# A change to a kernel

A Trainium2 kernel in Tile for eight cores. Each change is traced through the code before it is run; then its result is given, and at the end why.

## The inputs

From the reference program:

~~~python
kernel_name = 'mk_conv_preact_d2_conv_nchw128_485cb5'
~~~

The reference program's inputs, by name, type and shape, before any split over the cores:

~~~text
x: bfloat16 [16, 128, 128, 128]
L0_conv_w_in: bfloat16 [256, 128]
L0_conv_b_in: bfloat16 [256]
L0_conv_kg_w1: bfloat16 [256, 256]
L0_conv_kg_b1: bfloat16 [256]
L0_conv_kg_w2: bfloat16 [2304, 256]
L0_conv_kg_b2: bfloat16 [2304]
L0_conv_w_out: bfloat16 [128, 256]
L0_conv_b_out: bfloat16 [128]
L1_conv_freq_mask: bfloat16 [1, 128, 1, 1]
L1_conv_amp_w: bfloat16 [128, 128]
L1_conv_amp_b: bfloat16 [128]
L1_conv_phase_w: bfloat16 [128, 128]
L1_conv_phase_b: bfloat16 [128]
~~~

## The kernel

This version passes the check below. Parts that the changes do not touch are left out, as marked.

~~~python
import numpy as np
from concourse import mybir, bass
from concourse.libnrt import PhysicalAddress, get_dma_mask_from_physical
from concourse.replica_groups import logical_to_physical_core_id
BF = mybir.dt.bfloat16
F32 = mybir.dt.float32
AF = mybir.ActivationFunctionType
ALU = mybir.AluOpType
AX = mybir.AxisListType
ET = mybir.EngineType
NI, C, HID, NT = 16, 128, 256, 9
RPC, W = 16, 128
PX = RPC * W
NB, NU = 2, 12
GN_EPS = 1e-5
ALL8 = [list(range(8))]
BATCHES = [(0, 2), (2, 5), (5, 10), (10, 16)]
RING = 10
def input_shard_spec():
    return {}
def _constants():
    k = np.arange(128)
# ... lines 23 to 36 left out
                def val(h, w):
                    hh, ww = 16 * r + h + dy - 1, w + dx - 1
                    return 0.0 if (0 <= hh < 128 and 0 <= ww < 128) else -1.0
# ... lines 40 to 46 left out
def kernel(tc, ins, outs):
    nc = tc.nc
    ins = {k: v[tuple(slice(None) for _ in v.shape)] for k, v in ins.items()}
# ... lines 50 to 56 left out
    with ExitStack() as es:
        P = lambda name, bufs, **kw: es.enter_context(tc.tile_pool(name=name, bufs=bufs, **kw))
        cp = P("const", 1)
        wk = P("work", 2)
        sm = P("small", 2)
        pc = P("pc", 5, space=bass.MemoryType.PSUM)
        po = P("po", 2, space=bass.MemoryType.PSUM)
        ps = P("ps", 1, space=bass.MemoryType.PSUM)
        dp = P("dram", 1, space=bass.MemoryType.DRAM)
        def small(shape, dt, name, tag=None, bufs=None):
            kw = {} if bufs is None else {"bufs": bufs}
            return sm.tile(shape, dt, name=name, tag=tag or name, **kw)
        def psmall(name):
            return ps.tile([128, 512], F32, name=name, tag="ps")
        E_TOP, E_BOT = ((pid + 7) % 8) * RPC + RPC - 1, ((pid + 1) % 8) * RPC
        xt = {}
        def load_x(i, eng, halo=True):
            xt[i] = cp.tile([128, 18, W], BF, name=f"x{i}", tag="xr", bufs=RING)
            eng.dma_start(out=xt[i][:, 1:17, :], in_=x[i, :, bass.ds(pid * RPC, RPC), :])
            if halo:
                load_halo(i, eng)
        def load_halo(i, eng):
            eng.dma_start(out=xt[i][:, 0, :], in_=x[i, :, bass.ds(E_TOP, 1), :].rearrange("c h w -> c (h w)"))
            eng.dma_start(out=xt[i][:, 17, :], in_=x[i, :, bass.ds(E_BOT, 1), :].rearrange("c h w -> c (h w)"))
        def where(i):
            for bi, (a, b) in enumerate(BATCHES):
                if a <= i < b:
                    return bi, i - a
        lst = [small([128, b - a, 3], F32, f"lst{a}", tag=f"lst{a}", bufs=1) for a, b in BATCHES]
        def xflat(i):
            return xt[i][:, 1:17, :].rearrange("p h w -> p (h w)")
        def stat_sum(i):
            bi, j = where(i)
            junk = wk.tile([128, PX], BF, name=f"jk{i}", tag="e")[:] if i < 2 else xflat(i)
            nc.vector.tensor_scalar(out=junk, in0=xflat(i), scalar1=1.0, scalar2=0.0, op0=ALU.mult, op1=ALU.add, accum_out=lst[bi][:, j, 0:1])
            tick()
        def stat_sq(i, k, dve=False):
            bi, j = where(i)
            v = xflat(i)[:, k * 1024:(k + 1) * 1024]
            acc_ = lst[bi][:, j, 1 + k:2 + k]
            if dve:
                junk = wk.tile([128, PX], BF, name=f"jk{i}_{k}", tag="e")
                nc.vector.scalar_tensor_tensor(out=junk[:, 0:1024], in0=v, scalar=1.0, in1=v, op0=ALU.mult, op1=ALU.mult, accum_out=acc_)
            else:
                junk = wk.tile([128, 1024], BF, name=f"ja{i}_{k}", tag="jq", bufs=1)
                nc.scalar.activation(out=junk[:], in_=v, func=AF.Square, accum_out=acc_)
        batch_ev = {}
        def batch_exchange(bi):
            a, b = BATCHES[bi]
            n = b - a
            every = small([128, 8, n, 3], F32, f"ev_b{bi}", tag="ev", bufs=1)
            with tc.collective(replica_groups=ALL8, shared_outs=[every[:]], sems=1) as cc:
                cc.remote_dma_broadcast_einops(every[:].rearrange("p r n k -> p r (n k)"), lst[bi][:].rearrange("p n k -> p (n k)"), remote_sem=cc.sems[0], repeat="R p f -> S p R f")
                cc.wait_inc(cc.sems[0], 16, acquire=[every[:]])
            batch_ev[bi] = every
# ... lines 112 to 115 left out
        def defer(k, f):
            due.setdefault(clock[0] + k, []).append(f)
        def next_slot():
            clock[0] += 1
            for f in due.pop(clock[0], []):
                f()
        def tick():
            while chains:
                if next(chains[0], "end") != "end":
                    return
                chains.pop(0)
        def finish_chains():
            while chains:
                tick()
        def drain():
            while due:
                next_slot()
            finish_chains()
        def rsqrt_of_var(y, g0, g1, name, n):
            v = small([128, n, 1], F32, f"v_{name}", tag=f"v{n}")
            t = small([128, n, 1], F32, f"rt_{name}", tag=f"rt{n}")
            nc.vector.tensor_tensor(out=v[:], in0=g0, in1=g0, op=ALU.mult)
            yield
            nc.vector.tensor_tensor(out=v[:], in0=g1, in1=v[:], op=ALU.subtract)
            yield
            nc.vector.tensor_scalar(out=v[:], in0=v[:], scalar1=0.0, scalar2=GN_EPS, op0=ALU.max, op1=ALU.add)
            yield
            nc.vector.tensor_scalar(out=t[:].bitcast(I32), in0=v[:].bitcast(I32), scalar1=1, scalar2=None, op0=ALU.logical_shift_right)
            yield
            nc.vector.tensor_scalar(out=y[:].bitcast(I32), in0=t[:].bitcast(I32), scalar1=-1.0, scalar2=float(0x5F3759DF), op0=ALU.mult, op1=ALU.add)
            yield
            for _ in range(2):
                nc.vector.tensor_tensor(out=t[:], in0=y[:], in1=y[:], op=ALU.mult)
                yield
                nc.vector.scalar_tensor_tensor(out=t[:], in0=t[:], scalar=-0.5, in1=v[:], op0=ALU.mult, op1=ALU.mult)
                yield
                nc.vector.scalar_tensor_tensor(out=y[:], in0=t[:], scalar=1.5, in1=y[:], op0=ALU.add, op1=ALU.mult)
                yield
        man = es.enter_context(tc.manual_schedule(engines={ET.PE, ET.Activation, ET.DVE, ET.Pool, ET.SP}))
        load_x(0, nc.sync, halo=False)
        load_x(1, nc.sync, halo=False)
        base = cp.tile([128, 4, 128], F32, name="base")
        nc.scalar.dma_start(out=base[:], in_=base_d[:, :, :])
        win = wk.tile([128, 2, C], BF, name="win", tag="yb0")
        nc.scalar.dma_start(out=win[:], in_=ins["L0_conv_w_in"].rearrange("(h o) c -> o h c", h=2))
        w1 = wk.tile([128, 2, HID], BF, name="w1", tag="yb0")
        nc.scalar.dma_start(out=w1[:], in_=ins["L0_conv_kg_w1"].rearrange("(h o) c -> o h c", h=2))
        w2 = []
        for h in range(2):
            w2.append(wk.tile([128, NT, HID], BF, name=f"w2_{h}", tag="wt"))
            nc.sync.dma_start(out=w2[h][:], in_=ins["L0_conv_kg_w2"].rearrange("(h o t) j -> o h t j", h=2, t=NT)[:, h])
        vec = cp.tile([128, 8], BF, name="vec")
        for j, (nm, n) in enumerate([("L0_conv_b_in", 2), ("L0_conv_kg_b1", 2)]):
            nc.scalar.dma_start(out=vec[:, 2 * j:2 * j + 2], in_=ins[nm].rearrange("(h p) -> p h", h=2))
        binr = cp.tile([16, HID], BF, name="binr")
        nc.gpsimd.dma_start(out=binr[:], in_=ins["L0_conv_b_in"].rearrange("(a n) -> a n", a=1).broadcast_to((16, HID)))
        def load_b2(name, eng):
            t = small([16, 2304], BF, f"b2r_{name}", tag="bk", bufs=1)
            eng.dma_start(out=t[:], in_=ins["L0_conv_kg_b2"].rearrange("(a n) -> a n", a=1).broadcast_to((16, 2304)))
            return t
        b2r0 = load_b2("b0", nc.gpsimd)
        load_halo(0, nc.sync)
        border_f = wk.tile([128, 284], F32, name="border_f", tag="x1", bufs=3)
        nc.sync.dma_start(out=border_f[:], in_=border_d[bass.ds(pid, 1), :, :].rearrange("a p f -> p (a f)"))
        mask = cp.tile([128, 2], F32, name="mask")
        nc.sync.dma_start(out=mask[:], in_=mask_d[bass.ds(pid, 1), :, :].rearrange("a p f -> p (a f)"))
        for j, nm in enumerate(["L0_conv_b_out", "L1_conv_amp_b", "L1_conv_phase_b"]):
            nc.sync.dma_start(out=vec[:, 4 + j:5 + j], in_=ins[nm].rearrange("(p a) -> p a", a=1))
        nc.sync.dma_start(out=vec[:, 7:8], in_=ins["L1_conv_freq_mask"].rearrange("a c b d -> c (a b d)"))
        wout = wk.tile([128, 2, HID], BF, name="wout", tag="x1", bufs=3)
        nc.sync.dma_start(out=wout[:, 0, :], in_=ins["L0_conv_w_out"])
        nc.sync.dma_start(out=wout[:, 1, 0:128], in_=ins["L1_conv_amp_w"])
        nc.sync.dma_start(out=wout[:, 1, 128:256], in_=ins["L1_conv_phase_w"])
        ones = cp.tile([128, 128], BF, name="ones")
        nc.vector.memset(ones[:], 1.0)
        warm = small([128, 1], F32, "warm", bufs=1)
        nc.scalar.activation(out=warm[:], in_=ones[:, 0:1], func=AF.Mish)
        bkT = [cp.tile([128, HID], BF, name=f"bkT{j}") for j in range(3)]
        for j in range(3):
            nc.vector.memset(bkT[j][:], 0.0)
        identb = cp.tile([128, 128], BF, name="identb")
        nc.vector.tensor_copy(out=identb[:], in_=base[:, 3, :])
        def transpose_blocks(dst, blocks, name, eng):
            pt = pc.tile([128, 4, 128], BF, name=name, tag="pc")
            n = len(blocks)
            for j in range(n):
                nc.tensor.transpose(pt[:, j, :], blocks[j], identb[:])
            if eng is nc.scalar:
                nc.scalar.copy(out=dst, in_=pt[:, 0:n, :])
            else:
                nc.vector.tensor_copy(out=dst, in_=pt[:, 0:n, :])
        winT = cp.tile([128, 2, 128], BF, name="winT")
        winS = cp.tile([128, 2, HID], BF, name="winS")
        w1T = cp.tile([128, 4, 128], BF, name="w1T")
        w2T = cp.tile([128, 36, 128], BF, name="w2T")
        woutT = cp.tile([128, 2, 128], BF, name="woutT")
# ... lines 212 to 226 left out
        w2v = w2T[:].rearrange("p (h jh t) o -> p jh t h o", jh=2, t=NT)
        for k in range(2):
            nc.gpsimd.tensor_scalar(out=winS[:, k, :], in0=winT[:].rearrange("p h o -> p (h o)"), scalar1=1.0 - 0.5 * k, scalar2=None, op0=ALU.mult)
        vf = cp.tile([128, 8], F32, name="vf")
        nc.vector.tensor_copy(out=vf[:], in_=vec[:])
        border = cp.tile([128, 284], BF, name="border")
        nc.vector.tensor_copy(out=border[:], in_=border_f[:])
        s_all = cp.tile([128, NI], F32, name="s_all")
        kd = {bi: dp.tile([b - a, NU, HID], BF, name=f"kd{a}") for bi, (a, b) in enumerate(BATCHES) if bi}
        bkd = {bi: dp.tile([b - a, NT, HID], BF, name=f"bkd{a}") for bi, (a, b) in enumerate(BATCHES) if bi}
        bps = {}
        def hidden(bi):
            a, b = BATCHES[bi]
            n = b - a
            nm = f"b{bi}"
            every = batch_ev[bi]
            pg = psmall(f"pg_{nm}")
            nc.tensor.matmul(pg[:, 0:24 * n], lhsT=base[:, 2, :], rhs=every[:].rearrange("p r n k -> p (r n k)"), start=True, stop=True)
            red = small([128, n, 1], F32, f"red_{nm}", tag=f"red{n}")
            nc.vector.tensor_reduce(out=red[:, :, 0], in_=every[:, :, :, 0].rearrange("p r n -> p n r"), axis=AX.X, op=ALU.add)
            g = small([128, n, 3], F32, f"g_{nm}", tag=f"g{n}")
            nc.vector.tensor_reduce(out=g[:], in_=pg[:, 0:24 * n].rearrange("p (r n k) -> p n k r", r=8, k=3), axis=AX.X, op=ALU.add)
            nc.vector.tensor_tensor(out=g[:, :, 1:2], in0=g[:, :, 1:2], in1=g[:, :, 2:3], op=ALU.add)
            s = small([128, n, 1], F32, f"s_{nm}", tag=f"s{n}")
            if bi == 0:
                for _ in rsqrt_of_var(s, g[:, :, 0:1], g[:, :, 1:2], nm, n):
                    pass
            else:
                chains.append(rsqrt_of_var(s, g[:, :, 0:1], g[:, :, 1:2], nm, n))
                for _ in range(3):
                    yield
                finish_chains()
            zf = small([128, n, 1], F32, f"zf_{nm}", tag=f"zf{n}")
            nc.vector.scalar_tensor_tensor(out=zf[:], in0=red[:], scalar=1.0 / (8 * PX), in1=g[:, :, 0:1], op0=ALU.mult, op1=ALU.subtract)
            z = small([128, n, 1], BF, f"z_{nm}", tag=f"z{n}")
            nc.vector.tensor_tensor(out=z[:], in0=zf[:], in1=s[:], op=ALU.mult)
            yield
            pp = psmall(f"pp_{nm}")
            for h in range(2):
                nc.tensor.matmul(pp[:, h * n:(h + 1) * n], lhsT=winT[:, h, :], rhs=z[:, :, 0], start=True, stop=True)
            pooled = small([128, 2, n], BF, f"pl_{nm}", tag=f"pl{n}")
            for h in range(2):
                nc.vector.tensor_scalar(out=pooled[:, h, :], in0=pp[:, h * n:(h + 1) * n], scalar1=vf[:, h:h + 1], scalar2=None, op0=ALU.add)
            zm = small([128, n, 1], BF, f"zm_{nm}", tag=f"zm{n}")
            nc.vector.scalar_tensor_tensor(out=zm[:], in0=g[:, :, 0:1], scalar=-1.0, in1=s[:], op0=ALU.mult, op1=ALU.mult)
            nc.vector.tensor_copy(out=s_all[:, a:b], in_=s[:, :, 0])
            yield
            ph = psmall(f"ph_{nm}")
            for oh in range(2):
                for jh in range(2):
                    nc.tensor.matmul(ph[:, oh * n:(oh + 1) * n], lhsT=w1T[:, jh * 2 + oh, :], rhs=pooled[:, jh, :], start=(jh == 0), stop=(jh == 1))
            yield ph, zm
        def shifted_bias(bi, zm):
            n = BATCHES[bi][1] - BATCHES[bi][0]
            pb = psmall(f"pb_b{bi}")
            nc.tensor.matmul(pb[0:n, 0:HID], lhsT=zm[:, :, 0], rhs=winT[:].rearrange("p h o -> p (h o)"), start=True, stop=True)
            bp = small([16, HID], BF, f"bp_b{bi}", tag="bp", bufs=1)
            nc.vector.tensor_tensor(out=bp[0:n, :], in0=pb[0:n, 0:HID], in1=binr[0:n, :], op=ALU.add)
            bps[bi] = bp
        def batch(bi):
            a, b = BATCHES[bi]
            n = b - a
            nm = f"b{bi}"
            for r in hidden(bi):
                if r is None:
                    yield
            ph, zm = r
            hcx = small([128, 2, n], BF, f"hcx_{nm}", tag=f"hcx{n}")
            for h in range(2):
                nc.vector.tensor_scalar(out=hcx[:, h, :], in0=ph[:, h * n:(h + 1) * n], scalar1=vf[:, 2 + h:3 + h], scalar2=0.0, op0=ALU.add, op1=ALU.max)
            b2r = b2r0 if bi == 1 else load_b2(nm, nc.gpsimd)
            yield
            shifted_bias(bi, zm)
            yield
            ksb = small([16, NU, HID], BF, f"ksb_{nm}", tag="ksb", bufs=1)
            b2v = b2r[0:1, :].rearrange("p (o t) -> p t o", t=NT)
            for t0 in range(0, NT, 2):
                nt = min(2, NT - t0)
                pk = psmall(f"pk_{nm}_{t0}")
                nc.tensor.matmul(pk[0:n, 0:nt * HID], lhsT=ones[0:1, 0:n], rhs=b2v[:, t0:t0 + nt, :], start=True, stop=False)
                for jh in range(2):
                    nc.tensor.matmul(pk[0:n, 0:nt * HID], lhsT=hcx[:, jh, :], rhs=w2v[:, jh, t0:t0 + nt], start=False, stop=(jh == 1))
                o = t0 if t0 < 6 else t0 + 3
                nc.scalar.copy(out=ksb[0:n, o:o + nt, :], in_=pk[0:n, 0:nt * HID].rearrange("p (t o) -> p t o", t=nt))
                yield
            bk = small([16, NT, HID], BF, f"bk_{nm}", tag="bk", bufs=1)
            for q, o in enumerate((0, 3, 9)):
                nc.gpsimd.tensor_tensor(out=bk[0:n, 3 * q:3 * q + 3], in0=ksb[0:n, o:o + 3], in1=bps[bi][0:n, :].rearrange("p (a o) -> p a o", a=1).broadcast_to((n, 3, HID)), op=ALU.mult)
                yield
            nc.sync.dma_start(out=bkd[bi][:], in_=bk[0:n, :, :])
            for _ in winograd(ksb[0:n], nm):
                yield
            nc.sync.dma_start(out=kd[bi][:], in_=ksb[0:n])
            yield
        def winograd(k, nm):
            n = k.shape[0]
            e02 = small([128, 3, HID], BF, f"e02_{nm}", tag="e02", bufs=1)
            nc.vector.tensor_tensor(out=e02[0:n], in0=k[:, 0:3], in1=k[:, 9:12], op=ALU.add)
            yield
            nc.vector.tensor_tensor(out=k[:, 6:9], in0=e02[0:n], in1=k[:, 3:6], op=ALU.subtract)
            yield
            nc.vector.tensor_tensor(out=k[:, 3:6], in0=e02[0:n], in1=k[:, 3:6], op=ALU.add)
        kbs = {}
        b2d = b2r0[0:1, :].rearrange("p (o t) -> p t o", t=NT)
        def kernel_bias(pts, k, t0, nt):
            nc.tensor.matmul(pts[k][:, 0:nt * HID], lhsT=ones[0:1, :], rhs=b2d[:, t0:t0 + nt, :], start=True, stop=False)
        def direct(i, hb, pts=None, tap_engines="vvvvv"):
            kb = kbs[i] = wk.tile([128, NU, HID], BF, name=f"kb{i}", tag="kb", bufs=1)
            for k, t0 in enumerate(range(0, NT, 2)):
                nt = min(2, NT - t0)
                if pts is None:
                    pt = psmall(f"pk{i}_{t0}")
                    kernel_bias([pt], 0, t0, nt)
                else:
                    pt = pts[k]
                for jh in range(2):
                    nc.tensor.matmul(pt[:, 0:nt * HID], lhsT=hb[:, jh, :], rhs=w2v[:, jh, t0:t0 + nt], start=False, stop=(jh == 1))
                o = t0 if t0 < 6 else t0 + 3
                src = pt[:, 0:nt * HID].rearrange("p (t o) -> p t o", t=nt)
                if tap_engines[k] == "v":
                    nc.vector.tensor_copy(out=kb[:, o:o + nt], in_=src)
                else:
                    nc.scalar.copy(out=kb[:, o:o + nt], in_=src)
                yield
            bk = small([16, NT, HID], BF, f"bk{i}", tag="ksb", bufs=1)
            bpv = bps[0][0:2, :].rearrange("p (a o) -> p a o", a=1).broadcast_to((2, 3, HID))
            wg = winograd(kb[:], f"d{i}")
            eng = nc.gpsimd if i else nc.vector
            def shifted(o):
                eng.tensor_tensor(out=bk[0:2, min(o, 6):min(o, 6) + 3, :], in0=kb[0:2, o:o + 3], in1=bpv, op=ALU.mult)
            next(wg)
            shifted(3)
            if i:
                yield
            for _ in wg:
                if i:
                    yield
            if i == 0:
                part = weight_tensor(0)
            for o in (0, 9):
                shifted(o)
            nc.sync.dma_start(out=bkT[i][0:NT, :], in_=bk[i:i + 1, :, :])
            if i == 0:
                weight_part(0, *part, slice(128, 256))
            yield
        wts, biases = {}, {}
        def load_kernels(i):
            bi, j = where(i)
            kbs[i] = wk.tile([128, NU, HID], BF, name=f"kb{i}", tag="kb", bufs=1)
            nc.gpsimd.dma_start(out=kbs[i][:], in_=kd[bi][j:j + 1].broadcast_to((128, NU, HID)))
            nc.gpsimd.dma_start(out=bkT[i % 3][0:NT, :], in_=bkd[bi][j])
        def weight_tensor(i):
            kb = kbs[i]
            ws = wk.tile([128, 2, HID], BF, name=f"ws{i}", tag="ws")
            nc.vector.tensor_scalar(out=ws[:], in0=winS[:], scalar1=s_all[:, i:i + 1], scalar2=None, op0=ALU.mult)
            wt = wts[i] = wk.tile([128, NU, HID], BF, name=f"wt{i}", tag="wt")
            weight_part(i, kb, ws, slice(0, 128) if i == 0 else slice(0, 256))
            return kb, ws
        def weight_part(i, kb, ws, sl):
            eng = nc.vector if i in (0, 1, 2, 3, 5, 6, 10) else nc.gpsimd
            n = sl.stop - sl.start
            for k in range(2):
                v = lambda t: t[:, :, sl].rearrange("p (u x) o -> p u x o", x=3)[:, 1:3] if k == 0 else t[:, :, sl].rearrange("p (u x) o -> p u x o", x=3)[:, 0:4:3]
                eng.tensor_tensor(out=v(wts[i]), in0=v(kb), in1=ws[:, 1 - k, sl].rearrange("p (a b o) -> p a b o", a=1, b=1).broadcast_to((128, 2, 3, n)), op=ALU.mult)
            tick()
        def weight_bias(i):
            pbias = psmall(f"pbias{i}")
            for h in range(2):
                nc.tensor.matmul(pbias[:, h:h + 1], lhsT=bkT[i % 3][:, h * 128:(h + 1) * 128], rhs=ones[:, 0:1], start=True, stop=True)
            bias = biases[i] = small([128, 2], F32, f"bias{i}", tag="bias", bufs=4)
            nc.vector.tensor_copy(out=bias[:], in_=pbias[:, 0:2])
            tick()
        ds = {}
        def xform_tiles(i):
            if i not in ds:
                ds[i] = (wk.tile([128, 16, W], BF, name=f"e{i}", tag="e"), wk.tile([128, 2, 8, W], BF, name=f"d{i}", tag="d"))
        def xform_e(i, half):
            xform_tiles(i)
            if half == 0:
                nc.vector.tensor_scalar(out=xt[i][:, 0, :], in0=xt[i][:, 0, :], scalar1=mask[:, 0:1], scalar2=None, op0=ALU.mult)
            else:
                nc.vector.tensor_scalar(out=xt[i][:, 17, :], in0=xt[i][:, 17, :], scalar1=mask[:, 1:2], scalar2=None, op0=ALU.mult)
            a = 8 * half
            nc.vector.tensor_tensor(out=ds[i][0][:, a:a + 8, :], in0=xt[i][:, a:a + 8, :], in1=xt[i][:, a + 2:a + 10, :], op=ALU.subtract)
            tick()
        def xform_d(i, u, eng):
            xform_tiles(i)
            eng.tensor_tensor(out=ds[i][1][:, u], in0=xt[i][:, 2:17:2, :], in1=xt[i][:, 1:16:2, :], op=ALU.subtract if u else ALU.add)
        hs = {}
        pend = []
        def flush_mish():
            while pend:
                i, b, h, yb = pend.pop()
                nc.scalar.activation(out=yb[:], in_=yb[:], func=AF.Mish, bias=biases[i][:, h:h + 1], scale=1.0)
                hs[i, b, h] = yb
        def output_row(yb, u, pt, sd):
            if u == 0:
                nc.vector.tensor_tensor(out=yb[:, 0:8:2, :], in0=pt[:], in1=sd[u][:], op=ALU.add)
            else:
                nc.vector.tensor_tensor(out=yb[:, 1:8:2, :], in0=sd[u][:], in1=pt[:], op=ALU.subtract)
            tick()
        def conv(i, b, h, fill=()):
            wt, (de, d12) = wts[i], ds[i]
            rows = {0: de[:, 8 * b:8 * b + 8:2, :], 3: de[:, 8 * b + 1:8 * b + 8:2, :], 1: d12[:, 0, 4 * b:4 * b + 4, :], 2: d12[:, 1, 4 * b:4 * b + 4, :]}
            hsl = slice(h * 128, (h + 1) * 128)
            yb = wk.tile([128, 8, W], BF, name=f"yb{i}_{b}_{h}", tag=f"yb{h}")
            bkt = bkT[i % 3][:, hsl]
            m = {}
            for n, u in enumerate((1, 2, 0, 3)):
                next_slot()
                pt = pc.tile([128, 4, W], F32, name=f"pc{i}_{b}_{h}_{u}", tag="pc")
                last = 2 if u in (1, 2) else None
                for k, dx in enumerate((1, 0, 2)):
                    lo, hi = max(0, 1 - dx), W - max(0, dx - 1)
                    nc.tensor.matmul(pt[:, :, lo:hi], lhsT=wt[:, u * 3 + dx, hsl], rhs=rows[u][:, :, lo + dx - 1:hi + dx - 1], start=(k == 0), stop=(k == last))
                if u in (1, 2):
                    m[u] = wk.tile([128, 4, W], BF, name=f"m{i}_{b}_{h}_{u}", tag=f"m{u}")
                    nc.scalar.copy(out=m[u][:], in_=pt[:])
                else:
                    par = 0 if u == 0 else 1
                    if u == 0 and b == 0:
                        nc.tensor.matmul(pt[:, 0, 1:W - 1], lhsT=bkt, rhs=border[:, 32:158], start=False, stop=False)
                    if u == 3 and b == NB - 1:
                        nc.tensor.matmul(pt[:, 3, 1:W - 1], lhsT=bkt, rhs=border[:, 158:284], start=False, stop=False)
                    nc.tensor.matmul(pt[:, :, 0:W:W - 1], lhsT=bkt, rhs=border[:, b * 16 + par * 8:b * 16 + par * 8 + 8].rearrange("p (a b) -> p a b", a=4), start=False, stop=True)
                    defer(1, lambda u=u, pt=pt: output_row(yb, u, pt, sd))
                if u == 0:
                    flush_mish()
                    sd = {0: wk.tile([128, 4, W], BF, name=f"s{i}_{b}_{h}", tag="s"), 3: wk.tile([128, 4, W], BF, name=f"t{i}_{b}_{h}", tag="t")}
                    nc.vector.tensor_tensor(out=sd[0][:], in0=m[1][:], in1=m[2][:], op=ALU.add)
                    tick()
                    nc.vector.tensor_tensor(out=sd[3][:], in0=m[1][:], in1=m[2][:], op=ALU.subtract)
                    tick()
                for f in fill[n]:
                    f()
            pend.append((i, b, h, yb))
        x1s, acc = {}, {}
        def outproj(i, b, j):
            if b == 0 and j == 0:
                x1s[i] = wk.tile([128, PX], BF, name=f"x1_{i}", tag="x1", bufs=3)
                acc[i] = small([128, 2, 4], F32, f"acc{i}", tag="acc", bufs=4)
            q = 2 * b + j
            pt = po.tile([128, 512], F32, name=f"po{i}_{q}", tag="po")
# ... lines 470 to 472 left out
            def residual():
                nc.vector.scalar_tensor_tensor(out=x1, in0=pt[:], scalar=vf[:, 4:5], in1=xt[i][:, 1 + 4 * q:5 + 4 * q, :].rearrange("p a b -> p (a b)"), op0=ALU.add, op1=ALU.add, accum_out=acc[i][:, 0, q:q + 1])
                tick()
            def square():
                junk = wk.tile([128, 512], BF, name=f"jq{i}_{q}", tag="jq", bufs=1)
                nc.scalar.activation(out=junk[:], in_=x1, func=AF.Square, accum_out=acc[i][:, 1, q:q + 1])
# ... lines 479 to 482 left out
            def __init__(self, i):
                self.i = i
                self.every = small([128, 8, 2, 4], F32, f"evg{i}", tag="evg", bufs=3)
                self.cm = tc.collective(replica_groups=ALL8, shared_outs=[self.every[:]], sems=1)
                self.cc = self.cm.__enter__()
            def run(self):
                cc, i, every = self.cc, self.i, self.every
                cc.remote_dma_broadcast_einops(every[:].rearrange("p r k q -> p r (k q)"), acc[i][:].rearrange("p k q -> p (k q)"), remote_sem=cc.sems[0], repeat="R p f -> S p R f")
                cc.wait_inc(cc.sems[0], 16, acquire=[every[:]])
                evs[i] = every
                self.cm.__exit__(None, None, None)
        class Output:
            def __init__(self, j):
                self.j, self.np = j, 4
                self.rv = [wk.tile([128, 7, PX // 2], BF, name=f"rv{j}_{b}", tag="recv", bufs=3) for b in range(NB)]
                self.cm = tc.collective(replica_groups=ALL8, shared_outs=[t[:] for t in self.rv], sems=self.np, stream="out", alternate_barrier_sems=True)
                self.cc = self.cm.__enter__()
# ... lines 500 to 535 left out
        def prep1(i):
            chains.append(prep_chain(i))
        def prep2(i):
            finish_chains()
            m1, sm_ = l1[i]
            pb = psmall(f"pb1_{i}")
            nc.tensor.matmul(pb[:, 0:1], lhsT=mT[:], rhs=sm_[:], start=True, stop=True)
            b1 = small([128, 1], F32, f"b1_{i}", tag="b1", bufs=3)
            l1[i] = (m1, b1)
            nc.vector.tensor_tensor(out=b1[:], in0=c1[:], in1=pb[:, 0:1], op=ALU.subtract)
        def layer1(i, q):
            m1, b1 = l1[i]
            x1 = x1s[i][:, q * 512:(q + 1) * 512]
            pt = po.tile([128, 512], F32, name=f"pl{i}_{q}", tag="po")
            nc.tensor.matmul(pt[:], lhsT=m1[:], rhs=x1, start=True, stop=True)
            r = wk.tile([128, 512], BF, name=f"r{i}_{q}", tag="r", bufs=3)
            def add():
                nc.vector.tensor_tensor(out=x1, in0=r[:], in1=x1, op=ALU.add)
                tick()
            defer(1, lambda: nc.scalar.activation(out=r[:], in_=pt[:], func=AF.Relu, bias=b1[:], scale=1.0))
            defer(2, add)
        mT = cp.tile([128, 128], F32, name="mT")
        c1 = cp.tile([128, 1], F32, name="c1")
        def static_l1():
            fm = cp.tile([128, 1], F32, name="fm")
            nc.vector.tensor_scalar(out=fm[:], in0=vf[:, 7:8], scalar1=1.0 / 128, scalar2=None, op0=ALU.mult)
            awpf = wk.tile([128, 4, 128], F32, name="awpf", tag="x1", bufs=3)
            nc.scalar.copy(out=awpf[:, 0:2, :], in_=wout[:, 1, :].rearrange("p (a n) -> p a n", a=2))
            t1 = awpf[:, 2:4, :]
            transpose_blocks(woutT[:], [wout[:, 0, h * 128:(h + 1) * 128] for h in range(2)], "twout", nc.scalar)
            yield
            pm = psmall("pm1")
            for a in range(2):
                nc.tensor.matmul(pm[:, a * 128:(a + 1) * 128], lhsT=awpf[:, a, :], rhs=base[:, a, :], start=True, stop=True)
            nc.scalar.activation(out=t1.rearrange("p a n -> p (a n)"), in_=pm[:, 0:256], func=AF.Copy, scale=fm[:, 0:1])
            yield
            pm = psmall("pm2")
            for a in range(2):
                nc.tensor.matmul(pm[:, 0:128], lhsT=base[:, a, :], rhs=t1[:, a, :], start=(a == 0), stop=(a == 1))
            nc.scalar.copy(out=mT[:], in_=pm[:, 0:128])
            abpb = cp.tile([128, 2], F32, name="abpb")
            nc.vector.tensor_scalar(out=abpb[:, 0:1], in0=vf[:, 5:6], scalar1=1.0 / 128, scalar2=None, op0=ALU.mult)
            nc.vector.tensor_scalar(out=abpb[:, 1:2], in0=vf[:, 6:7], scalar1=-1.0 / 128, scalar2=None, op0=ALU.mult)
            yield
            pm = psmall("pm3")
            for a in range(2):
                nc.tensor.matmul(pm[:, 0:1], lhsT=base[:, a, :], rhs=abpb[:, a:a + 1], start=(a == 0), stop=(a == 1))
            nc.vector.tensor_copy(out=c1[:], in_=pm[:, 0:1])
            yield
        F = lambda f, *a: (lambda: f(*a))
        xform_d(0, 0, nc.gpsimd)
        xform_d(0, 1, nc.gpsimd)
        pts = [pc.tile([128, 512], F32, name=f"pk0_{k}", tag="pc") for k in range(5)]
        for k, t0 in enumerate(range(0, NT, 2)):
            kernel_bias(pts, k, t0, min(2, NT - t0))
        for i in range(2, 5):
            for k in range(2):
                stat_sq(i, k)
        for r in hidden(0):
            pass
        ph, zm = r
        hb = []
        for img in range(2):
            hb.append(cp.tile([128, 2, 128], BF, name=f"hb{img}"))
            for h in range(2):
                nc.vector.tensor_scalar(out=hb[img][:, h, :], in0=ph[:, 2 * h + img:2 * h + img + 1].broadcast_to((128, 128)), scalar1=vf[:, 2 + h:3 + h], scalar2=0.0, op0=ALU.add, op1=ALU.max)
        shifted_bias(0, zm)
        xform_e(0, 0)
        xform_e(0, 1)
        for i in range(2, 5):
            stat_sum(i)
        for _ in direct(0, hb[0], pts, "sssss"):
            pass
        gathers = {}
        def open_stats(i):
            gathers[i] = Gather(i)
        def exchange_stats(i):
            gathers[i].run()
        def send(i):
            Output(i).send(x1s[i])
        from collections import defaultdict
        plan = [defaultdict(list) for _ in range(NI)]
        def put(i, s, *fs):
            if i < NI:
                plan[i][s].extend(fs)
        def put_steps(i, s, make, n):
            box = []
            def step():
                if not box:
                    box.append(make())
                next(box[0], None)
            for k in range(n):
                put(i + (s + k) // 16, (s + k) % 16, step)
            return i + (s + n) // 16, (s + n) % 16
        def put_stat(i, s, j):
            put(i, s, F(stat_sum, j), F(stat_sq, j, 0))
            put(i, s + 1, F(stat_sq, j, 1))
        put(0, 0, F(batch_exchange, 1))
        put(0, 0, lambda: [load_x(j, nc.sync) for j in range(5, 8)])
        put(1, 0, lambda: [load_x(j, nc.sync) for j in range(8, 10)])
        put(0, 3, F(weight_bias, 0))
        put_steps(0, 2, lambda: direct(1, hb[1], None, "sssss"), 10)
        put_steps(0, 6, static_l1, 4)
        put(0, 12, F(weight_tensor, 1))
        put(0, 14, F(weight_bias, 1))
        li, ls = put_steps(0, 6, lambda: batch(1), 20)
        put(1, 10, F(load_kernels, 2))
        put(1, 15, F(weight_tensor, 2), F(weight_bias, 2), F(load_kernels, 3))
        put_stat(0, 14, 5)
        put_stat(1, 2, 6)
        put_stat(1, 6, 7)
        put_stat(1, 13, 8)
        put_stat(2, 2, 9)
        put_steps(3, 0, lambda: batch(2), 20)
        put(4, 4, F(load_kernels, 5))
        put_stat(4, 2, 10)
        put_stat(4, 10, 11)
        put_stat(5, 2, 12)
        put_stat(5, 10, 13)
        put_stat(6, 2, 14)
        put_stat(7, 2, 15)
        put_steps(8, 0, lambda: batch(3), 20)
        put(9, 4, F(load_kernels, 10))
        for i in range(NI):
            p = i - 1
            if i > 0:
                put(i, 4, F(outproj, p, 1, 0))
                put(i, 5, F(outproj, p, 1, 1))
            if i > 1:
                put(i, 6, F(prep2, i - 2))
                for k, s in enumerate((8, 9, 10, 11)):
                    put(i, s, F(layer1, i - 2, k))
            if i > 0:
                put(i, 8, F(exchange_stats, p))
                i > 1 and put(i, 14, F(send, i - 2))
                put(i, 13 if i < NI - 1 else 11, F(prep1, p))
            if i == 2:
                put(i, 8, F(batch_exchange, 2))
            if i == 7:
                put(i, 8, F(batch_exchange, 3))
            if i + 1 < NI:
                put(i, 0 if i < 2 else 8, F(xform_d, i + 1, 0, nc.gpsimd), F(xform_d, i + 1, 1, nc.gpsimd))
                put(i, 10, F(xform_e, i + 1, 0))
                put(i, 13, F(xform_e, i + 1, 1))
            put(i, 14, F(open_stats, i))
            put(i, 12, F(outproj, i, 0, 0))
            put(i, 13, F(outproj, i, 0, 1))
            if 1 <= i and i + 9 < NI:
                put(i, 13, F(load_x, i + 9, nc.sync))
            if i in (2, 4, 5, 9):
                put(i, 13 if i in (4, 9) else 5, F(weight_tensor, i + 1))
                put(i, 14 if i in (4, 9) else 6, F(weight_bias, i + 1))
            elif 2 <= i < NI - 1:
                put(i, 0, F(weight_tensor, i + 1))
                put(i, 1, F(weight_bias, i + 1))
            if 1 < i and i + 2 < NI and i not in (3, 8):
                put(i, 14 if i in (4, 9) else 8, F(load_kernels, i + 2))
        for i in range(NI):
            for k, (b, h) in enumerate(((0, 0), (0, 1), (1, 0), (1, 1))):
                conv(i, b, h, [plan[i][4 * k + n] for n in range(4)])
        p = NI - 1
        next_slot()
        prep2(p - 1)
# ... lines 699 to 722 left out
~~~

## The check

Each version is built for the chip and then run in the instruction-level simulator with its race detector on. The run must end, and the outputs must be finite and agree with the reference within bounds. A version can fail by a data race, a semaphore race, a deadlock, NaN or inf, wrong values, a read of memory that it has not written, or a refusal by the build. The simulator fills memory that was never written with NaN and refuses most reads of bytes that still belong to an earlier tile. Tile gives a tile its slot at its first write; tiles of one tag take their slots in the order in which the code first writes them, while other ready work may be reordered; a deadlock over slots is found when the kernel is built.

## Change 1, to the kernel above

~~~diff
--- before.py
+++ after.py
@@ -156,7 +156,7 @@
         load_x(1, nc.sync, halo=False)
         base = cp.tile([128, 4, 128], F32, name="base")
         nc.scalar.dma_start(out=base[:], in_=base_d[:, :, :])
-        win = wk.tile([128, 2, C], BF, name="win", tag="yb0")
+        win = cp.tile([128, 2, C], BF, name="win")
         nc.scalar.dma_start(out=win[:], in_=ins["L0_conv_w_in"].rearrange("(h o) c -> o h c", h=2))
         w1 = wk.tile([128, 2, HID], BF, name="w1", tag="yb0")
         nc.scalar.dma_start(out=w1[:], in_=ins["L0_conv_kg_w1"].rearrange("(h o) c -> o h c", h=2))
@@ -167,13 +167,8 @@
         vec = cp.tile([128, 8], BF, name="vec")
         for j, (nm, n) in enumerate([("L0_conv_b_in", 2), ("L0_conv_kg_b1", 2)]):
             nc.scalar.dma_start(out=vec[:, 2 * j:2 * j + 2], in_=ins[nm].rearrange("(h p) -> p h", h=2))
-        binr = cp.tile([16, HID], BF, name="binr")
-        nc.gpsimd.dma_start(out=binr[:], in_=ins["L0_conv_b_in"].rearrange("(a n) -> a n", a=1).broadcast_to((16, HID)))
-        def load_b2(name, eng):
-            t = small([16, 2304], BF, f"b2r_{name}", tag="bk", bufs=1)
-            eng.dma_start(out=t[:], in_=ins["L0_conv_kg_b2"].rearrange("(a n) -> a n", a=1).broadcast_to((16, 2304)))
-            return t
-        b2r0 = load_b2("b0", nc.gpsimd)
+        b2o = cp.tile([128, 2, NT], BF, name="b2o")
+        nc.gpsimd.dma_start(out=b2o[:], in_=ins["L0_conv_kg_b2"].rearrange("(h o t) -> o h t", h=2, t=NT))
         load_halo(0, nc.sync)
         border_f = wk.tile([128, 284], F32, name="border_f", tag="x1", bufs=3)
         nc.sync.dma_start(out=border_f[:], in_=border_d[bass.ds(pid, 1), :, :].rearrange("a p f -> p (a f)"))
@@ -276,14 +271,8 @@
                 for jh in range(2):
                     nc.tensor.matmul(ph[:, oh * n:(oh + 1) * n], lhsT=w1T[:, jh * 2 + oh, :], rhs=pooled[:, jh, :], start=(jh == 0), stop=(jh == 1))
             yield ph, zm
-        def shifted_bias(bi, zm):
-            n = BATCHES[bi][1] - BATCHES[bi][0]
-            pb = psmall(f"pb_b{bi}")
-            nc.tensor.matmul(pb[0:n, 0:HID], lhsT=zm[:, :, 0], rhs=winT[:].rearrange("p h o -> p (h o)"), start=True, stop=True)
-            bp = small([16, HID], BF, f"bp_b{bi}", tag="bp", bufs=1)
-            nc.vector.tensor_tensor(out=bp[0:n, :], in0=pb[0:n, 0:HID], in1=binr[0:n, :], op=ALU.add)
-            bps[bi] = bp
-        def batch(bi):
+        kernels = {}
+        def generate(bi):
             a, b = BATCHES[bi]
             n = b - a
             nm = f"b{bi}"
@@ -294,85 +283,91 @@
             hcx = small([128, 2, n], BF, f"hcx_{nm}", tag=f"hcx{n}")
             for h in range(2):
                 nc.vector.tensor_scalar(out=hcx[:, h, :], in0=ph[:, h * n:(h + 1) * n], scalar1=vf[:, 2 + h:3 + h], scalar2=0.0, op0=ALU.add, op1=ALU.max)
-            b2r = b2r0 if bi == 1 else load_b2(nm, nc.gpsimd)
-            yield
-            shifted_bias(bi, zm)
-            yield
-            ksb = small([16, NU, HID], BF, f"ksb_{nm}", tag="ksb", bufs=1)
-            b2v = b2r[0:1, :].rearrange("p (o t) -> p t o", t=NT)
-            for t0 in range(0, NT, 2):
-                nt = min(2, NT - t0)
-                pk = psmall(f"pk_{nm}_{t0}")
-                nc.tensor.matmul(pk[0:n, 0:nt * HID], lhsT=ones[0:1, 0:n], rhs=b2v[:, t0:t0 + nt, :], start=True, stop=False)
-                for jh in range(2):
-                    nc.tensor.matmul(pk[0:n, 0:nt * HID], lhsT=hcx[:, jh, :], rhs=w2v[:, jh, t0:t0 + nt], start=False, stop=(jh == 1))
-                o = t0 if t0 < 6 else t0 + 3
-                nc.scalar.copy(out=ksb[0:n, o:o + nt, :], in_=pk[0:n, 0:nt * HID].rearrange("p (t o) -> p t o", t=nt))
-                yield
-            bk = small([16, NT, HID], BF, f"bk_{nm}", tag="bk", bufs=1)
-            for q, o in enumerate((0, 3, 9)):
-                nc.gpsimd.tensor_tensor(out=bk[0:n, 3 * q:3 * q + 3], in0=ksb[0:n, o:o + 3], in1=bps[bi][0:n, :].rearrange("p (a o) -> p a o", a=1).broadcast_to((n, 3, HID)), op=ALU.mult)
-                yield
-            nc.sync.dma_start(out=bkd[bi][:], in_=bk[0:n, :, :])
-            for _ in winograd(ksb[0:n], nm):
-                yield
-            nc.sync.dma_start(out=kd[bi][:], in_=ksb[0:n])
-            yield
-        def winograd(k, nm):
-            n = k.shape[0]
-            e02 = small([128, 3, HID], BF, f"e02_{nm}", tag="e02", bufs=1)
-            nc.vector.tensor_tensor(out=e02[0:n], in0=k[:, 0:3], in1=k[:, 9:12], op=ALU.add)
-            yield
-            nc.vector.tensor_tensor(out=k[:, 6:9], in0=e02[0:n], in1=k[:, 3:6], op=ALU.subtract)
-            yield
-            nc.vector.tensor_tensor(out=k[:, 3:6], in0=e02[0:n], in1=k[:, 3:6], op=ALU.add)
+            yield
+            pk = psmall(f"pk_{nm}")
+            for h in range(2):
+                nc.tensor.matmul(pk[:, (18 + h) * n:(19 + h) * n], lhsT=winT[:, h, :], rhs=zm[:, :, 0], start=True, stop=True)
+            for t in range(NT):
+                for h in range(2):
+                    for jh in range(2):
+                        nc.tensor.matmul(pk[:, (2 * t + h) * n:(2 * t + h + 1) * n], lhsT=w2T[:, (h * 2 + jh) * NT + t, :], rhs=hcx[:, jh, :], start=(jh == 0), stop=(jh == 1))
+                if t % 3 == 2:
+                    yield
+            kk = small([128, n, NT, 2], BF, f"kk_{nm}", tag="kk", bufs=1)
+            nc.vector.tensor_tensor(out=kk[:], in0=pk[:, 0:18 * n].rearrange("p (t h n) -> p n t h", t=NT, h=2), in1=b2o[:].rearrange("p (a h) t -> p a t h", a=1).broadcast_to((128, n, NT, 2)), op=ALU.add)
+            bp = small([128, n, 2], F32, f"bp_{nm}", tag="bp", bufs=1)
+            nc.vector.tensor_tensor(out=bp[:], in0=pk[:, 18 * n:20 * n].rearrange("p (h n) -> p n h", h=2), in1=vf[:, 0:2].rearrange("p (a h) -> p a h", a=1).broadcast_to((128, n, 2)), op=ALU.add)
+            kw = small([128, n, NU, 2], BF, f"kw_{nm}", tag="kw", bufs=1)
+            e02 = small([128, n, 3, 2], BF, f"e02_{nm}", tag="e02", bufs=1)
+            nc.vector.tensor_tensor(out=e02[:], in0=kk[:, :, 0:3], in1=kk[:, :, 6:9], op=ALU.add)
+            nc.vector.tensor_copy(out=kw[:, :, 0:3], in_=kk[:, :, 0:3])
+            nc.vector.tensor_tensor(out=kw[:, :, 3:6], in0=e02[:], in1=kk[:, :, 3:6], op=ALU.add)
+            nc.vector.tensor_tensor(out=kw[:, :, 6:9], in0=e02[:], in1=kk[:, :, 3:6], op=ALU.subtract)
+            nc.vector.tensor_copy(out=kw[:, :, 9:12], in_=kk[:, :, 6:9])
+            kernels[bi] = kk, bp, kw
+            yield
+        def kernel_biases(bi):
+            kk, bp, _ = kernels[bi]
+            n = kk.shape[1]
+            bk = small([128, n, NT, 2], BF, f"bk_b{bi}", tag="bk", bufs=1)
+            nc.vector.tensor_tensor(out=bk[:], in0=kk[:], in1=bp[:].rearrange("p n (a h) -> p n a h", a=1).broadcast_to((128, n, NT, 2)), op=ALU.mult)
+            return bk
+        def batch(bi):
+            a, b = BATCHES[bi]
+            n = b - a
+            yield from generate(bi)
+            kw = kernels[bi][2]
+            bk = kernel_biases(bi)
+            yield
+            m = n // 2 if n > 5 else n
+            blocks = [kw[:, k:k + m].rearrange("p n u h -> p (n u h)") for k in range(0, n, m)] + [bk[:].rearrange("p n t h -> p (n t h)")]
+            pt = ps.tile([128, 3, 128], BF, name=f"ptk_b{bi}", tag="ps")
+            sb = small([128, 3, 128], BF, f"ksb_b{bi}", tag="ksb", bufs=1)
+            for k, blk in enumerate(blocks):
+                w = blk.shape[1]
+                nc.tensor.transpose(pt[0:w, k, :], blk, identb[:])
+                nc.scalar.copy(out=sb[0:w, k, :], in_=pt[0:w, k, :])
+            for k in range(len(blocks) - 1):
+                nc.sync.dma_start(out=kd[bi][k * m:(k + 1) * m].rearrange("n u (h o) -> (n u h) o", h=2), in_=sb[0:24 * m, k, :])
+            nc.sync.dma_start(out=bkd[bi][:].rearrange("n t (h o) -> (n t h) o", h=2), in_=sb[0:18 * n, len(blocks) - 1, :])
+            yield
+        def direct_biases():
+            bk = kernel_biases(0)
+            pt = ps.tile([128, 3, 128], BF, name="ptk_b0", tag="ps")
+            sb = small([128, 3, 128], BF, "ksb_b0", tag="ksb", bufs=1)
+            for i in range(2):
+                nc.tensor.transpose(pt[0:18, i, :], bk[:, i].rearrange("p t h -> p (t h)"), identb[:])
+                nc.scalar.copy(out=sb[0:18, i, :], in_=pt[0:18, i, :])
+                nc.sync.dma_start(out=bkT[i][0:NT, :].rearrange("t (h o) -> t h o", h=2), in_=sb[0:18, i, :])
+        def direct(i, eng, evac):
+            kw = kernels[0][2]
+            dg = wk.tile([128, 2, NU, 128], BF, name=f"dg{i}", tag="kb", bufs=2)
+            wt = wts[i] = wk.tile([128, NU, HID], BF, name=f"wt{i}", tag="wt")
+            sh = small([128, 2], F32, f"sh{i}", tag="sh")
+            nc.vector.tensor_copy(out=sh[:, 0:1], in_=s_all[:, i:i + 1])
+            nc.vector.tensor_scalar(out=sh[:, 1:2], in0=s_all[:, i:i + 1], scalar1=0.5, scalar2=None, op0=ALU.mult)
+            for h in range(2):
+                for u in (1, 2, 0, 3):
+                    ku = kw[:, i, 3 * u:3 * u + 3, h:h + 1].broadcast_to((128, 3, 128))
+                    eng.tensor_tensor(out=dg[:, h, 3 * u:3 * u + 3, :], in0=identb[:].rearrange("p (a o) -> p a o", a=1).broadcast_to((128, 3, 128)), in1=ku, op=ALU.mult)
+            yield
+            for h in range(2):
+                for q, u in enumerate((1, 2, 0, 3)):
+                    pt = (pc if i == 0 else po).tile([128, 512], F32, name=f"pw{i}_{h}_{u}", tag="pc" if i == 0 else "po")
+                    nc.tensor.matmul(pt[:, 0:384], lhsT=win[:, h, :], rhs=dg[:, h, 3 * u:3 * u + 3, :].rearrange("p u o -> p (u o)"), start=True, stop=True)
+                    o = wt[:, 3 * u:3 * u + 3, h * 128:(h + 1) * 128]
+                    src = pt[:, 0:384].rearrange("p (u o) -> p u o", u=3)
+                    sc = sh[:, 1:2] if u in (1, 2) else sh[:, 0:1]
+                    if evac[q] == "v":
+                        nc.vector.tensor_scalar(out=o, in0=src, scalar1=sc, scalar2=None, op0=ALU.mult)
+                    else:
+                        nc.scalar.activation(out=o, in_=src, func=AF.Copy, scale=sc)
+                    yield
         kbs = {}
-        b2d = b2r0[0:1, :].rearrange("p (o t) -> p t o", t=NT)
-        def kernel_bias(pts, k, t0, nt):
-            nc.tensor.matmul(pts[k][:, 0:nt * HID], lhsT=ones[0:1, :], rhs=b2d[:, t0:t0 + nt, :], start=True, stop=False)
-        def direct(i, hb, pts=None, tap_engines="vvvvv"):
-            kb = kbs[i] = wk.tile([128, NU, HID], BF, name=f"kb{i}", tag="kb", bufs=1)
-            for k, t0 in enumerate(range(0, NT, 2)):
-                nt = min(2, NT - t0)
-                if pts is None:
-                    pt = psmall(f"pk{i}_{t0}")
-                    kernel_bias([pt], 0, t0, nt)
-                else:
-                    pt = pts[k]
-                for jh in range(2):
-                    nc.tensor.matmul(pt[:, 0:nt * HID], lhsT=hb[:, jh, :], rhs=w2v[:, jh, t0:t0 + nt], start=False, stop=(jh == 1))
-                o = t0 if t0 < 6 else t0 + 3
-                src = pt[:, 0:nt * HID].rearrange("p (t o) -> p t o", t=nt)
-                if tap_engines[k] == "v":
-                    nc.vector.tensor_copy(out=kb[:, o:o + nt], in_=src)
-                else:
-                    nc.scalar.copy(out=kb[:, o:o + nt], in_=src)
-                yield
-            bk = small([16, NT, HID], BF, f"bk{i}", tag="ksb", bufs=1)
-            bpv = bps[0][0:2, :].rearrange("p (a o) -> p a o", a=1).broadcast_to((2, 3, HID))
-            wg = winograd(kb[:], f"d{i}")
-            eng = nc.gpsimd if i else nc.vector
-            def shifted(o):
-                eng.tensor_tensor(out=bk[0:2, min(o, 6):min(o, 6) + 3, :], in0=kb[0:2, o:o + 3], in1=bpv, op=ALU.mult)
-            next(wg)
-            shifted(3)
-            if i:
-                yield
-            for _ in wg:
-                if i:
-                    yield
-            if i == 0:
-                part = weight_tensor(0)
-            for o in (0, 9):
-                shifted(o)
-            nc.sync.dma_start(out=bkT[i][0:NT, :], in_=bk[i:i + 1, :, :])
-            if i == 0:
-                weight_part(0, *part, slice(128, 256))
-            yield
         wts, biases = {}, {}
         def load_kernels(i):
             bi, j = where(i)
-            kbs[i] = wk.tile([128, NU, HID], BF, name=f"kb{i}", tag="kb", bufs=1)
+            kbs[i] = wk.tile([128, NU, HID], BF, name=f"kb{i}", tag="kb", bufs=2)
             nc.gpsimd.dma_start(out=kbs[i][:], in_=kd[bi][j:j + 1].broadcast_to((128, NU, HID)))
             nc.gpsimd.dma_start(out=bkT[i % 3][0:NT, :], in_=bkd[bi][j])
         def weight_tensor(i):
@@ -380,15 +375,9 @@
             ws = wk.tile([128, 2, HID], BF, name=f"ws{i}", tag="ws")
             nc.vector.tensor_scalar(out=ws[:], in0=winS[:], scalar1=s_all[:, i:i + 1], scalar2=None, op0=ALU.mult)
             wt = wts[i] = wk.tile([128, NU, HID], BF, name=f"wt{i}", tag="wt")
-            weight_part(i, kb, ws, slice(0, 128) if i == 0 else slice(0, 256))
-            return kb, ws
-        def weight_part(i, kb, ws, sl):
-            eng = nc.vector if i in (0, 1, 2, 3, 5, 6, 10) else nc.gpsimd
-            n = sl.stop - sl.start
             for k in range(2):
-                v = lambda t: t[:, :, sl].rearrange("p (u x) o -> p u x o", x=3)[:, 1:3] if k == 0 else t[:, :, sl].rearrange("p (u x) o -> p u x o", x=3)[:, 0:4:3]
-                eng.tensor_tensor(out=v(wts[i]), in0=v(kb), in1=ws[:, 1 - k, sl].rearrange("p (a b o) -> p a b o", a=1, b=1).broadcast_to((128, 2, 3, n)), op=ALU.mult)
-            tick()
+                v = lambda t: t[:].rearrange("p (u x) o -> p u x o", x=3)[:, 1:3] if k == 0 else t[:].rearrange("p (u x) o -> p u x o", x=3)[:, 0:4:3]
+                nc.gpsimd.tensor_tensor(out=v(wt), in0=v(kb), in1=ws[:, 1 - k, :].rearrange("p (a b o) -> p a b o", a=1, b=1).broadcast_to((128, 2, 3, HID)), op=ALU.mult)
         def weight_bias(i):
             pbias = psmall(f"pbias{i}")
             for h in range(2):
@@ -585,27 +574,18 @@
         F = lambda f, *a: (lambda: f(*a))
         xform_d(0, 0, nc.gpsimd)
         xform_d(0, 1, nc.gpsimd)
-        pts = [pc.tile([128, 512], F32, name=f"pk0_{k}", tag="pc") for k in range(5)]
-        for k, t0 in enumerate(range(0, NT, 2)):
-            kernel_bias(pts, k, t0, min(2, NT - t0))
         for i in range(2, 5):
             for k in range(2):
                 stat_sq(i, k)
-        for r in hidden(0):
+        for _ in generate(0):
             pass
-        ph, zm = r
-        hb = []
-        for img in range(2):
-            hb.append(cp.tile([128, 2, 128], BF, name=f"hb{img}"))
-            for h in range(2):
-                nc.vector.tensor_scalar(out=hb[img][:, h, :], in0=ph[:, 2 * h + img:2 * h + img + 1].broadcast_to((128, 128)), scalar1=vf[:, 2 + h:3 + h], scalar2=0.0, op0=ALU.add, op1=ALU.max)
-        shifted_bias(0, zm)
+        for _ in direct(0, nc.vector, "vsvs"):
+            pass
+        direct_biases()
         xform_e(0, 0)
         xform_e(0, 1)
         for i in range(2, 5):
             stat_sum(i)
-        for _ in direct(0, hb[0], pts, "sssss"):
-            pass
         gathers = {}
         def open_stats(i):
             gathers[i] = Gather(i)
@@ -634,28 +614,27 @@
         put(0, 0, lambda: [load_x(j, nc.sync) for j in range(5, 8)])
         put(1, 0, lambda: [load_x(j, nc.sync) for j in range(8, 10)])
         put(0, 3, F(weight_bias, 0))
-        put_steps(0, 2, lambda: direct(1, hb[1], None, "sssss"), 10)
-        put_steps(0, 6, static_l1, 4)
-        put(0, 12, F(weight_tensor, 1))
+        d1 = direct(1, nc.gpsimd, "ssss")
+        put(0, 1, lambda: next(d1))
+        for k in range(8):
+            put(0, 6 + k, lambda: next(d1))
+        put_steps(0, 3, static_l1, 4)
+        put_steps(0, 6, lambda: batch(1), 15)
         put(0, 14, F(weight_bias, 1))
-        li, ls = put_steps(0, 6, lambda: batch(1), 20)
-        put(1, 10, F(load_kernels, 2))
-        put(1, 15, F(weight_tensor, 2), F(weight_bias, 2), F(load_kernels, 3))
+        put(1, 6, F(load_kernels, 2))
         put_stat(0, 14, 5)
         put_stat(1, 2, 6)
         put_stat(1, 6, 7)
         put_stat(1, 13, 8)
         put_stat(2, 2, 9)
-        put_steps(3, 0, lambda: batch(2), 20)
-        put(4, 4, F(load_kernels, 5))
+        put_steps(2, 13, lambda: batch(2), 15)
         put_stat(4, 2, 10)
         put_stat(4, 10, 11)
         put_stat(5, 2, 12)
         put_stat(5, 10, 13)
         put_stat(6, 2, 14)
         put_stat(7, 2, 15)
-        put_steps(8, 0, lambda: batch(3), 20)
-        put(9, 4, F(load_kernels, 10))
+        put_steps(7, 13, lambda: batch(3), 15)
         for i in range(NI):
             p = i - 1
             if i > 0:
@@ -682,14 +661,11 @@
             put(i, 13, F(outproj, i, 0, 1))
             if 1 <= i and i + 9 < NI:
                 put(i, 13, F(load_x, i + 9, nc.sync))
-            if i in (2, 4, 5, 9):
-                put(i, 13 if i in (4, 9) else 5, F(weight_tensor, i + 1))
-                put(i, 14 if i in (4, 9) else 6, F(weight_bias, i + 1))
-            elif 2 <= i < NI - 1:
-                put(i, 0, F(weight_tensor, i + 1))
-                put(i, 1, F(weight_bias, i + 1))
-            if 1 < i and i + 2 < NI and i not in (3, 8):
-                put(i, 14 if i in (4, 9) else 8, F(load_kernels, i + 2))
+            if 1 <= i < NI - 1:
+                put(i, 10 if i == 1 else 0, F(weight_tensor, i + 1))
+                put(i, 11 if i == 1 else 1, F(weight_bias, i + 1))
+            if i > 0 and i + 2 < NI:
+                put(i, 12, F(load_kernels, i + 2))
         for i in range(NI):
             for k, (b, h) in enumerate(((0, 0), (0, 1), (1, 0), (1, 1))):
                 conv(i, b, h, [plan[i][4 * k + n] for n in range(4)])
~~~

### Trace

1. The hunks in order.
 - `win` moves from `wk` tag "yb0" to `cp`, so it lives on.
 - `binr`, `load_b2` and `b2r0` go; `b2o` [128, 2, 9] BF is loaded on gpsimd.
 - `shifted_bias` goes; `generate(bi)` does transposed generation in one PSUM tile `pk`, then `kk`, `bp`, `kw`, `e02`.
 - `kernel_biases`, a new `batch` (PE transposes into `ptk`, `ksb`, DMAs to `kd`/`bkd`), `direct_biases` and a new `direct` (tags "kb" bufs=2, "wt", "sh", "pc"/"po") are added.
 - `load_kernels` takes bufs=2; `weight_tensor` runs whole on gpsimd, without `tick()`.
 - The prologue and the plan slots change.

2. `b2o` load. Source index is (h o t) viewed as `o h t`: 256·9 = 2304 elements, so h=2, o=128, t=9. The destination [128, 2, 9] has matching shape with last-dim runs of 9. The old weights used `(h o t) j` with the same order, so the index is consistent.

3. `win` and its readers. `win` holds [o, h, c]. `direct` uses `lhsT=win[:, h, :]`, K=o, M=c, with `dg[:, h, ...]` as rhs [o, 384]. The product is sum over o of win[o,c]·diag(k[o]) = w_in[o,c]·k[o], in column o, which is wt[c, u, o]. The old form was kb·winS·s with the 0.5 on rows u in (1,2); `sh` gives s[c] per partition and 0.5·s for u in (1,2). In the old code `winS[:,1]` is 0.5 and k=0 takes `[:,1:3]` with `ws[:, 1]`. They agree.

4. `pk` in `generate`. For n=2, columns 0..40; n=6, 120 columns; within 512. Does `w2T` index `(h * 2 + jh) * NT + t` fit `w2v`, "p (h jh t) o"? Yes: h outermost, jh, t. lhsT is [j, o] for that block and rhs `hcx[:, jh, :]` is [j, n]; output [o, n]. Groups: the zm matmuls each start and stop; then each jh pair completes before the next start. A `first_mm` clears bits of the whole bank, but only one group is open at any time, so no partial sum is lost. The two zm columns are finished and data stays. This closes.

5. PSUM tag "ps" has one buffer, and `batch` yields between uses. `pk` is allocated, then after t=2 a yield, t=5 a yield, t=8 a yield; only the next step's vector ops read it. Meanwhile another generator or fill may first-write another "ps" tile. In slot order: `batch(1)` starts at put_steps(0, 6), 15 steps to slot 20, that is image 0 slots 6–15 and image 1 slots 0–4. Also using "ps": `weight_bias(0)` at slot 3, `static_l1` at slots 4–6, `weight_bias(1)` at slot 14, `prep2`, and the chain that `prep1` starts.
 Steps of `batch(1)`: `hidden` yields None 3 times in the chain wait (steps 0–2), then after z (step 3), after s_all (step 4), then yields `ph, zm`, which is not None, so the loop goes on; the outer loop then ends. `hcx` and yield are in step 5, assuming the partly omitted head lines stay. Step 6: pk, zm columns, t=0..2, yield. Step 7: t=3..5. Step 8: t=6..8, yield. Step 9: kk etc., yield.
 Step 0 is slot 6, so step 6 is slot 12, step 7 slot 13, step 8 slot 14, step 9 slot 15.
 At slot 14, `put(0, 14, F(weight_bias, 1))` is placed after the batch steps. Its `pbias1` matmul needs the "ps" slot, while `pk_b1` is still to be read at slot 15.

6. What does that do? `pbias1` is first written after pk's last matmul, and waits for the release of `pk_b1`, whose last readers are the `kk` and `bp` adds at slot 15 on vector. Within slot 14 the code after the matmul is `nc.vector.tensor_copy(out=bias[:], in_=pbias[:, 0:2])`, on vector, before `kk` in program order. The kernel opens `tc.manual_schedule(engines={ET.PE, ET.Activation, ET.DVE, ET.Pool, ET.SP})`, so engine order is the written order. DVE would reach the `bias` copy, which waits for PE's `pbias1`, which waits for `pk_b1`'s release, which waits for `kk` on DVE behind the copy. That is a cycle, provided the step count is right.

7. Check the count. In `put_steps`, `step()` makes the generator on first call and runs `next` in each, so step 0 is slot 6. In `hidden` for bi=1: no yield before the chain append; `for _ in range(3): yield` gives nexts 0, 1, 2; next 3 runs `finish_chains`, zf, z, then yields; next 4 runs pp, pooled, zm, `s_all`, yields; next 5 runs ph and yields (ph, zm), not None, so `generate` does not yield; `hidden` resumes and ends; `hcx`, then yield. Next 6: pk, t=0,1,2, yield at t=2. Next 7: t=3..5. Next 8: t=6..8, yield. Next 9: kk. Slots 12, 13, 14, 15. The count holds: 15 steps cover 5 more nexts (10 to 14) of which 10 is reached after `kernel_biases`' yield.

8. Could another order in slot 14 save it? The plan list for (0,14): `batch(1)` step 8 is put first, by `put_steps(0, 6, ...)`; then `weight_bias(1)`, then `put_stat`. So step 8 runs before `weight_bias(1)`, and kk comes at slot 15. If it ran before step 8, `pbias1` would still fall between pk's first write (slot 12) and kk. No order within the slot helps. In the old plan `weight_bias(1)` also sat at slot 14, but each `pk` was consumed inside one step by the copy before its yield, so nothing was held across slots.

9. Other "ps" users in the hold window of slots 12–15: `prep2` needs i>1, absent for image 0; `static_l1` ends at slot 6 and holds `pm` only within a step. In `batch(2)`, starting at (2,13), step 6 is (3,3) and step 9 (3,6); `weight_bias(4)` is at (3,1), before pk. `prep2(1)` at (3,6) is put after the batch step, so kk comes first. `batch(3)` from (7,13) behaves alike with (8,3)–(8,6). Those close.

10. Remaining places. PE transposes: `pt[0:w, k, :]` BF with w=24·3=72 for n=3, 120 for n=5 and 72 for m=3 of n=6; `bk` widths 54, 90, 108; all at most 128. `direct` for image 1 uses `po` with both write and evacuation before its yield. `next(d1)` at slot 1, then 8 more nexts at slots 6–13 match the 8 yields after the first. `bkT[0]` rows come from 18 partitions viewed as t, h, o, element order matching (t h). `load_kernels(2)` at (1,6) follows `batch(1)`'s end at (1,4).

11. Can Tile avoid the cycle by moving the DVE copy? The manual schedule names DVE and PE, and both instructions are in those queues. The body of that scheduler is not printed, but order of first writes in a tag is fixed anyway: `pbias1` after `pk_b1`. If DVE order were free, kk could overtake; under the named engines it is kept. The forecast is a slot deadlock, certain under the written order: DVE waits at the `bias` copy for PE, and PE at `pbias1` waits for the `pk_b1` slot whose release is behind DVE. It is met at build time, ahead of any numerical result; no other fault was found.

Verdict before the run: it deadlocks (chance of passing: 8 in 100).

### Result

The version deadlocked.

~~~text
concourse.bass_interp.DeadlockException: Deadlock detected!
Tile pbias1_748 (needed by I-749, InstMatmult from kernel.py::384) is waiting for a slot of tag 'ps' of pool 'ps' (bufs=1); all of that tag's slots are held by pk_b1_676.
If the tiles on a line above must be live at the same time, raise bufs= for their tag or give some of them another tag.
Core 0, ins I-750, InstMatmult from kernel.py::384 deadlocked waiting for instruction I-749, InstMatmult from kernel.py::384 to start in instruction I-750
Core 0, ins I-752, InstTensorCopy from kernel.py::386 deadlocked waiting for instruction I-750, InstMatmult from kernel.py::384 to complete in instruction I-752
Core 0, ins I-752, InstTensorCopy from kernel.py::386 deadlocked waiting for instruction I-749, InstMatmult from kernel.py::384 to complete in instruction I-752
Core 0, ins I-753, InstTensorScalarPtr from kernel.py::91 deadlocked waiting for instruction I-752, InstTensorCopy from kernel.py::386 to start in instruction I-753
Core 0, ins I-755, InstActivation from kernel.py::102 deadlocked waiting for instruction I-753, InstTensorScalarPtr from kernel.py::91 to complete in instruction I-755
Core 0, ins I-760, InstActivation from kernel.py::467 deadlocked waiting for instruction I-755, InstActivation from kernel.py::102 to start in instruction I-760
Core 0, ins I-761, InstTensorTensor from kernel.py::413 deadlocked waiting for instruction I-753, InstTensorScalarPtr from kernel.py::91 to start in instruction I-761
Core 0, ins I-763, InstMatmult from kernel.py::430 deadlocked waiting for instruction I-750, InstMatmult from kernel.py::384 to start in instruction I-763
Core 0, ins I-764, InstMatmult from kernel.py::430 deadlocked waiting for instruction I-763, InstMatmult from kernel.py::430 to start in instruction I-764
Core 0, ins I-765, InstMatmult from kernel.py::430 deadlocked waiting for instruction I-763, InstMatmu
~~~

## Trying a fix

Steps 5 to 8 found this fault: `pbias1_748`, first written by I-749, waits for the one `ps` slot that `pk_b1_676` holds, and the `bias` copy I-752 keeps `kk` waiting on DVE. `weight_bias(1)` has to fall outside slots 12 to 15 of image 0.

~~~diff
--- before.py
+++ after.py
@@ -621,5 +621,5 @@
         put_steps(0, 3, static_l1, 4)
         put_steps(0, 6, lambda: batch(1), 15)
-        put(0, 14, F(weight_bias, 1))
+        put(1, 0, F(weight_bias, 1))
         put(1, 6, F(load_kernels, 2))
         put_stat(0, 14, 5)
~~~

At (1, 0) `kk` and `bp` have already been written in slot (0, 15), so the slot of `pk_b1` is free, and `ptk_b1` comes only in the next slot. `bias1` is first needed at (1, 6), and `bkT[1]` is filled in the prologue, so no reader comes too early. The later batches keep clear of `weight_bias`. The risk left is a race or wrong values in the new transposes and DMAs, which the build stop hid. Chance of passing: 77 in 100.

The patched version passed the check.

The pass confirms that moving `weight_bias(1)` to (1, 0) cures the fault and that no second fault for the check lay behind it; the patched version was not run on a chip. The transposed generation stays whole, and image 1's bias is written two slots later. The cause's "has to fall outside slots 12 to 15" is too strong: at slot 15, put after the `batch(1)` step, it would follow the `kk` and `bp` adds.

## Why change 1 failed

The deciding rule is that a one-buffer tag has one holder at a time, so a new tile waits for the last read of the old one. The pool line with `P("ps", 1, ...)` gives the one buffer, `psmall` puts both tiles under tag `ps`, and the message names the holder and the waiter. The manual schedule keeps the written order of PE and DVE, so the releasing reads cannot overtake the copy. Before the change `weight_bias(1)` sat at the same slot, but each `pk` was copied out before the yield.

On a chip. The build stops while the instructions are being ordered, so no program exists and nothing reaches a chip.

The trace in hindsight. The forecast of a slot deadlock was right. Steps 5 to 8 decided it: the slot count, the DVE order, and the check that no order inside slot 14 helps. The message's line in which I-753, the next DVE instruction, waits for I-752 to start settles the doubt in step 11 whether DVE order might be free. The patched version's pass bears out step 9, that the later batches close.

False words:
- Step 1, "`weight_tensor` runs whole on gpsimd": `ws` is still made by `nc.vector.tensor_scalar`; only the two products are on gpsimd.
- Step 4, "n=2, columns 0..40": 20·2 = 40 columns, 0 to 39.
- Step 7, "10 is reached after `kernel_biases`' yield": next 10 runs `kernel_biases` up to that yield, and next 11 does the transposes and DMAs.

Step 11's scheduler argument rested on a scheduler body that is not printed.

To carry over. When a generator stepped through a slot plan is rewritten so that a tile of a one-buffer tag lives across a yield, list every other first write to that tag planned between its first write and its last read, and check which engine queue holds the release behind it.
